# Deeper buffering of the relation-tile loads, with two extra buffers borrowed from the neighbour arena and from the permutation buffer

A Trainium2 kernel in raw Bass, reviewed for correctness before it was run.

## The reference

~~~python
import numpy as np
import jax
import jax.numpy as jnp
def _softmax(x, axis=-1):
    return jax.nn.softmax(x, axis=axis)
def _gelu(x):
    return jax.nn.gelu(x, approximate=True)
def _silu(x):
    return jax.nn.silu(x)
def _sigmoid(x):
    return jax.nn.sigmoid(x)
def _layernorm(x, axis=-1, eps=1e-05):
    m = jnp.mean(x, axis=axis, keepdims=True)
    v = jnp.var(x, axis=axis, keepdims=True)
    return (x - m) / jnp.sqrt(v + eps)
def _scatter_add(tgt, idx, src, axis=0):
    return tgt.at[idx].add(src)
def _segment_sum(src, seg, n):
    return jax.ops.segment_sum(src, seg, n)
kernel_name = 'mk_gnn_preln_d2_gnn_r64_f3a61f'
def setup_inputs(seed: int=0):
    np.random.seed(seed)
    _w = jnp.asarray
    def _rec_inputs():
        import jax
        import jax.numpy as jnp
        _gk = jax.random.key(seed)
        x = -5.025e-05 + 0.9999 * jax.random.normal(jax.random.fold_in(_gk, 1), (100000, 64), jnp.float32)
        src = jax.random.randint(jax.random.fold_in(_gk, 2), (50000,), 0, 100000, jnp.int32)
        dst = jnp.minimum((100000 * jax.random.uniform(jax.random.fold_in(_gk, 3), (50000,)) ** 2.0).astype(jnp.int32), 99999)
        _o = jnp.argsort(dst, stable=True)
        src = src[_o]
        dst = dst[_o]
        edge_attr_64 = -2.25437e-05 + 0.999858 * jax.random.normal(jax.random.fold_in(_gk, 12), (50000, 64), jnp.float32)
        edge_type_32 = jax.random.randint(jax.random.fold_in(_gk, 14), (50000,), 0, 32, jnp.int32)
        return (x, src, dst, edge_attr_64, edge_type_32)
    x, src, dst, edge_attr_64, edge_type_32 = _rec_inputs()
    def _L0_gnn_setup():
        import jax, jax.numpy as jnp
        import numpy as np
        N = 15625
        IN, HID, OUT = (64, 128, 64)
        def _gcn_layer(x, W, b, src, dst, n):
            h = x @ W
            deg = jnp.zeros((n,), x.dtype).at[dst].add(1.0) + 1.0
            dinv = jax.lax.rsqrt(deg)
            norm = dinv[src] * dinv[dst]
            agg = jnp.zeros((n, h.shape[1]), h.dtype).at[dst].add(h[src] * norm[:, None])
            return agg + h * (dinv * dinv)[:, None] + b
        key = jax.random.key(seed)
        k1, k2, k3 = jax.random.split(key, 3)
        x = jax.random.normal(k1, (N, IN), jnp.float32)
        i = jnp.arange(N - 1)
        edge_index = jnp.stack([jnp.concatenate([i, i + 1]), jnp.concatenate([i + 1, i])]).astype(jnp.int64)
        W1 = jax.random.normal(k2, (IN, HID), jnp.float32) * (1.0 / np.sqrt(IN))
        b1 = jnp.zeros((HID,), jnp.float32)
        W2 = jax.random.normal(k3, (HID, OUT), jnp.float32) * (1.0 / np.sqrt(HID))
        b2 = jnp.zeros((OUT,), jnp.float32)
        return {'x': x, 'edge_index': edge_index, 'W1': W1, 'b1': b1, 'W2': W2, 'b2': b2}
    _L0_gnn_all = _L0_gnn_setup()
    _L0_gnn_in = {k: v for k, v in _L0_gnn_all.items() if k in ('W1', 'b1', 'W2', 'b2')}
    del _L0_gnn_all
    def _L1_gnn_setup():
        import jax, jax.numpy as jnp
        import numpy as np
        NEG_SLOPE = 0.01
        N, E, D, R = (100000, 15625, 64, 32)
        key = jax.random.key(seed)
        ks = jax.random.split(key, 8)
        return {'nfeat': jax.random.normal(ks[0], (N, D), dtype=jnp.float32), 'efeat': jax.random.normal(ks[1], (E, D), dtype=jnp.float32), 'src': jax.random.randint(ks[2], (E,), 0, N, dtype=jnp.int32), 'dst': jax.random.randint(ks[3], (E,), 0, N, dtype=jnp.int32), 'etype': jax.random.randint(ks[4], (E,), 0, R, dtype=jnp.int32), 'relation_weight': jax.random.normal(ks[5], (R, D, D), dtype=jnp.float32) * 0.05, 'res_w1': jax.random.normal(ks[6], (D, D), dtype=jnp.float32) * 0.05, 'res_w2': jax.random.normal(ks[7], (D, D), dtype=jnp.float32) * 0.05}
    _L1_gnn_all = _L1_gnn_setup()
    _L1_gnn_in = {k: v for k, v in _L1_gnn_all.items() if k in ('relation_weight', 'res_w1', 'res_w2')}
    del _L1_gnn_all
    return {'x': x, 'src': src, 'dst': dst, 'edge_attr_64': edge_attr_64, 'edge_type_32': edge_type_32, 'L0_gnn_W1': _L0_gnn_in['W1'], 'L0_gnn_b1': _L0_gnn_in['b1'], 'L0_gnn_W2': _L0_gnn_in['W2'], 'L0_gnn_b2': _L0_gnn_in['b2'], 'L1_gnn_relation_weight': _L1_gnn_in['relation_weight'], 'L1_gnn_res_w1': _L1_gnn_in['res_w1'], 'L1_gnn_res_w2': _L1_gnn_in['res_w2']}
def reference(x, src, dst, edge_attr_64, edge_type_32, L0_gnn_W1, L0_gnn_b1, L0_gnn_W2, L0_gnn_b2, L1_gnn_relation_weight, L1_gnn_res_w1, L1_gnn_res_w2):
    import jax
    import jax.numpy as jnp
    def _L0_gnn_ref(x, edge_index, W1, b1, W2, b2):
        import jax, jax.numpy as jnp
        import numpy as np
        N = 15625
        IN, HID, OUT = (64, 128, 64)
        def _gcn_layer(x, W, b, src, dst, n):
            h = x @ W
            deg = jnp.zeros((n,), x.dtype).at[dst].add(1.0) + 1.0
            dinv = jax.lax.rsqrt(deg)
            norm = dinv[src] * dinv[dst]
            agg = jnp.zeros((n, h.shape[1]), h.dtype).at[dst].add(h[src] * norm[:, None])
            return agg + h * (dinv * dinv)[:, None] + b
        src, dst = (edge_index[0], edge_index[1])
        n = x.shape[0]
        h = _gcn_layer(x, W1, b1, src, dst, n)
        h = jax.nn.relu(h)
        out = _gcn_layer(h, W2, b2, src, dst, n)
        return out
    def _L1_gnn_ref(nfeat, efeat, src, dst, etype, relation_weight, res_w1, res_w2):
        import jax, jax.numpy as jnp
        import numpy as np
        NEG_SLOPE = 0.01
        N, D = nfeat.shape
        h = nfeat
        h_proj = jnp.einsum('nd,rde->rne', h, relation_weight)
        t_r = h_proj[etype, src]
        h_r = h_proj[etype, dst]
        att = jnp.sum(t_r * jnp.tanh(h_r + efeat), axis=-1)
        seg_max = jax.lax.stop_gradient(jax.ops.segment_max(att, dst, num_segments=N))
        att_exp = jnp.exp(att - seg_max[dst])
        denom = jax.ops.segment_sum(att_exp, dst, num_segments=N)
        a = att_exp / denom[dst]
        msg = h[src] * a[:, None]
        h_nb = jax.ops.segment_sum(msg, dst, num_segments=N)
        out = jax.nn.leaky_relu((h + h_nb) @ res_w1.T, NEG_SLOPE) + jax.nn.leaky_relu(h * h_nb @ res_w2.T, NEG_SLOPE)
        return out
    edge_index = jnp.stack([src, dst])
    h = jnp.maximum(_layernorm(x, axis=-1), 0.0)
    x = x + _L0_gnn_ref(h, edge_index, L0_gnn_W1, L0_gnn_b1, L0_gnn_W2, L0_gnn_b2)
    h = jnp.maximum(_layernorm(x, axis=-1), 0.0)
    x = x + _L1_gnn_ref(h, edge_attr_64, src, dst, edge_type_32, L1_gnn_relation_weight, L1_gnn_res_w1, L1_gnn_res_w2)
    return x
_drawn_inputs = setup_inputs
def setup_inputs(seed=0):
    import zlib
    import numpy as np
    out = dict(_drawn_inputs(seed))
    spreads = {'L0_gnn_b1': (0.0, 0.1), 'L0_gnn_b2': (0.0, 0.1)}
    factors = {}
    for name, (base, spread) in spreads.items():
        noise = np.random.default_rng([zlib.crc32(name.encode()), seed]).standard_normal(out[name].shape)
        drawn = base * np.exp(spread * noise) if base else spread * noise
        out[name] = jnp.asarray(drawn.astype(out[name].dtype))
    for name, factor in factors.items():
        out[name] = (out[name] * factor).astype(out[name].dtype)
    return out
~~~

## The kernel before

This version passed the check below.

Parts that the change does not touch are left out, as marked.

~~~python
import itertools
from contextlib import ExitStack
import concourse.bass as bass
from concourse import mybir
ALU = mybir.AluOpType
ACT = mybir.ActivationFunctionType
AX = mybir.AxisListType
F32 = mybir.dt.float32
F16 = mybir.dt.float16
I32 = mybir.dt.int32
BF16 = mybir.dt.bfloat16
P = 128
N = 100000
E = 50000
D = 64
HID = 128
R = 32
EPS = 1e-5
MM = 512
CB = 16
BROWS = P * CB
NB = -(-N // BROWS)
NPAD = NB * BROWS
BW = CB * D
TAIL_P = (N - (NB - 1) * BROWS) // CB
TAIL_SPLIT = TAIL_P // 16 * 16
TW = D + 2
KN = NB * CB
KE = 392
EFULL = E // KE
ETAIL = E - EFULL * KE
GT = 14
GE = KE // GT
EPAD = P * KE
ESPLIT = 112
GW = GT * D
SC = GT + 1
DW = D + 1
RG = 4
RW = 3 * D
PART_STEPS = (0, 8, 15, 20, 24, 28)
PARTS = len(PART_STEPS) - 1
PART_COLS = [(KE - GT * PART_STEPS[k + 1], KE - GT * PART_STEPS[k]) for k in range(PARTS)]
PART_TILES = [-(-(hi - lo + R - 1) // RG) * RG for lo, hi in PART_COLS]
PART_TILE0 = [sum(PART_TILES[:k]) for k in range(PARTS + 1)]
KS = PART_TILE0[PARTS]
KH = max(PART_TILES)
NJ = KS // RG
PIECES_FREE = [KE - PART_COLS[k][1] for k in range(PARTS)]
KEY_PAD = 1 << 20
SKIP = 1 << 20
SLOT_SKIP = 1 << 24
FAR = 1e30
TINY = 1e-30
OWN = 5
OWN_EARLY = 12
NBR = 10
QX = 5
Q_STEPS = NB + 3
Q_EARLY = 24
SUM2 = 4
SB = 3
ZW = 1668
ZN = KS * RW // ZW
def after(eng, sem, value):
    if value > 0:
        eng.wait_ge(sem, value)
class Steps:
    def __init__(self, eng, sem):
        self.eng, self.sem, self.n = eng, sem, 0
    def did(self, ins):
        ins.then_inc(self.sem, 1)
        self.n += 1
    def wait(self):
        self.eng.wait_ge(self.sem, self.n)
    def do(self, ins):
        self.did(ins)
        self.wait()
def build(nc, x, src, dst, eattr, etype, w1, b1, w2, b2, relw, rw1, rw2, out):
    with ExitStack() as ctx:
        def sb(name, shape, dt=F32):
            return ctx.enter_context(nc.sbuf_tensor(name, shape, dt))
        def sem(name):
            return ctx.enter_context(nc.semaphore(name))
        def ring(name, n=2):
            return [sem(f"{name}_{k}") for k in range(n)]
        def sems(prefix, names):
            return {k: sem(f"{prefix}_{k}") for k in names.split()}
        node_rows = nc.dram_tensor("input_and_place_by_node", (NPAD, TW), F32).ap()
        g1_t = nc.dram_tensor("g1_by_node_and_edge", (NPAD + EPAD, D), F32).ap()
        h_t = nc.dram_tensor("h_by_node_and_edge", (NPAD + EPAD, D), F32).ap()
        xd_t = nc.dram_tensor("x_of_destination", (EPAD, D), F32).ap()
        a_t = nc.dram_tensor("layer_input_of_destination", (EPAD, D), F32).ap()
        x1d_t = nc.dram_tensor("x1_of_destination", (EPAD, D), F32).ap()
        slot_t = nc.dram_tensor("slot_rows", (P * KS + KE, RW), F32).ap()
        ident = sb("ident", [P, P])
        upper = sb("upper", [P, P])
        ones = sb("ones", [P, P])
# ... lines 99 to 152 left out
        banks = ctx.enter_context(nc.psum_tensor("banks", [P, 8, MM], F32))
        def part(buffer, at, shape, dt=F32):
            n = 1
            for k in shape:
                n *= k
            words = buffer[:, at:at + (n + 1) // 2] if dt in (F16, BF16) else buffer[:, at:at + n]
            words = words if dt == F32 else words.bitcast(dt)
            if len(shape) == 1:
                return words
            if len(shape) == 2:
                return words.rearrange("p (a b) -> p a b", b=shape[1])
            return words.rearrange("p (a b c) -> p a b c", b=shape[1], c=shape[2])
        tx = part(arena, 0, [3, BW])
        tsq = part(arena, 3 * BW, [BW])
# ... lines 167 to 186 left out
        SW = D * SC
# ... lines 188 to 211 left out
        Z0 = (NBR - 6) * GT * TW
        qg1_in = part(work, Z0, [2, BW])
        qx = part(work, Z0 + 2 * BW, [QX, BW])
        qsq = part(work, Z0 + (3 + QX) * BW, [BW])
        qh = part(work, Z0 + (4 + QX) * BW, [2, BW])
        qout = part(work, Z0 + (6 + QX) * BW, [2, BW])
        qht = part(arena, E0 + 11 * GW, [2, MM])
        qlk = part(arena, E0 + 11 * GW + 2 * MM, [2, BW])
        slot_score = [part(spare, 0, [PART_TILES[0]]), part(spare, PART_TILES[0], [PART_TILES[1]])]
        S0 = PART_TILES[0] + PART_TILES[1]
        picked = [part(spare, S0, [KH], F16), part(work, 17536, [KH], F16)]
        lane_hot = part(spare, S0 + KH // 2, [2, 2 * P], BF16)
        L0 = S0 + KH // 2 + 2 * P
        ident_h = part(spare, L0, [P], BF16)
        pieces = part(spare, L0 + P // 2, [3, KH], BF16)
        rest = part(spare, S0 + KH // 2, [KH])
        lanes_t = part(pos, P, [P], BF16)
        tile_no = part(pos, 2 * P, [KH], F16)
        tile_rel = part(tmp_b, 2 * P, [KH], F16)
        perm = part(work, 0, [2, GT, RW])
        rel_sb = part(work, 5376, [R, P])
        slot_w = part(work, 9472, [SB, RG, RW])
        slot_ht = part(work, 11776, [2, MM])
        phd = part(work, 12800, [GW])
        pd1 = part(work, 13696, [SW])
        pmat = part(work, 14656, [SW])
        prun = part(work, 15616, [2, SW])
        slot_z = [part(dsti.bitcast(F32), 0, [RG, D]), part(dinv_e, 0, [RG, D])]
        slot_q = part(tmp_a, 0, [RG, D])
        FW = DW * SC
        fd1 = part(work, 0, [FW])
        fmat = part(work, FW, [FW])
        frun = part(work, 2 * FW, [2, FW])
        fmask = part(work, 4 * FW, [GT, DW])
        F0 = 4 * FW + DW * GT
        fhd = part(work, F0, [2, GW])
        fx1 = part(work, F0 + 2 * GW, [2, GW])
        ftwo = part(work, F0 + 4 * GW, [2 * GW])
        fnb = part(work, F0 + 6 * GW, [GW])
        fhalf = part(work, F0 + 7 * GW, [GW])
        fout = part(work, F0 + 8 * GW, [2, GW])
        ft = part(work, F0 + 10 * GW, [2, MM])
        flk = part(work, F0 + 10 * GW + 2 * MM, [GT, P])
# ... lines 255 to 261 left out
        def cols(ap):
            return ap.rearrange("p (c f) -> p c f", f=D)
        def by_feature(ap):
            return ap.rearrange("p (f t) -> p f t", t=SC)
        def by_column(ap):
            return ap.rearrange("p (f t) -> p t f", t=SC)
        def bank(k, n=1):
            return banks[:, k:k + n, :].rearrange("p a b -> p (a b)")
        def wide(ap, c, f=D):
            return ap.unsqueeze(2).to_broadcast([P, c, f])
        def over_features(ap, f=D):
            return ap.unsqueeze(1).to_broadcast([P, f, ap.shape[1]])
        def b2_over(c):
            return b2_sb[:].unsqueeze(1).to_broadcast([P, c, D])
        def group(g):
            return slice(g * GT, (g + 1) * GT)
        hi_key = pos
        lo_made, hi_made, hot_used = sem("lo_one_hots_made"), sem("hi_one_hots_made"), sem("one_hots_used")
        filled, dst_here, loaded = sem("filled"), sem("destinations_loaded"), sem("inputs_loaded")
        consts, prep, prep_pe, prep_act = sem("pool_steps"), sem("prep_steps"), sem("prep_products"), sem("prep_roots")
        T = sems("t", "steps centered square var std h flat")
        t_in, t_out = ring("t_x_loaded", 3), ring("t_rows_stored")
        Q = sems("q", "turned at h relu u g1 added x1 hn scaled hturned ht o os lk out")
        q_in, q_g1, q_h, q_out = ring("q_loaded", 3), ring("q_g1_stored"), ring("q_h_stored"), ring("q_out_stored")
        got, own_kept = ring("rows_gathered", NBR), ring("own_x_stored", OWN)
        OWN_ALL = [16 * GT * len(range(k, GE, OWN)) if k < OWN else 0 for k in range(NBR)]
        NEAR_ALL = [OWN_ALL[k] + 16 * GT * len(range(k, GE, NBR)) for k in range(NBR)]
        SUM2_ALL = [NEAR_ALL[k] + 16 * GT * len(range(k, GE, SUM2)) for k in range(SUM2)]
        placed = sem("places_sent")
        S = sems("e", "centered square var std self mat d1 run place a turned at h relu u g1")
        e_in, e_a, e_g1s = ring("edges_loaded"), ring("e_a_stored"), ring("e_g1_stored")
        zeroed, counted, sort = sem("slots_zeroed"), sem("relations_counted"), sem("sort_steps")
        G = sems("d", "d1 mat run x1 h")
# ... lines 295 to 297 left out
        C = sems("perm", "mat hs run hf")
        c_ef, c_hd, c_sent = ring("perm_features"), sem("perm_hd_loaded"), ring("perm_sent")
        rel = sems("rel", "turned ht tr z th q score")
        rel_in = ring("rel_loaded", SB)
        pick = sems("pick", "turned lanes spread hot found done split")
        edge_steps = sem("edge_steps")
# ... lines 304 to 306 left out
        N_LOADS = 6 + 9
        ROWS_STORED = [16 * ((NB + 1) // 2), 16 * (NB // 2)]
        OUT_STORED = [16 * ((NB + 1) // 2) + 16, 16 * (NB // 2)]
        EDGE_ROWS = 16 * (GE // 2)
        SENT = 16 * GT * (GE // 2)
        OWN_KEPT = [16 * len(range(k, GE, OWN)) for k in range(OWN)]
        ctx.enter_context(nc.allow_non_contiguous_dma(reason="one number in each partition"))
        block = ctx.enter_context(nc.Block())
        def beside_e(g):
            return range(g * Q_EARLY // GE, (g + 1) * Q_EARLY // GE)
        def beside_d(g):
            late = Q_STEPS - Q_EARLY
            return range(Q_EARLY + g * late // GE, Q_EARLY + (g + 1) * late // GE)
        def all_landed(eng, signals, counts):
            for q, signal in enumerate(signals):
                eng.wait_ge(signal, counts[q] if isinstance(counts, list) else counts)
        def own_here(eng, g):
            eng.wait_ge(got[g % OWN], 16 * GT * (g // OWN + 1))
        def near_here(eng, g):
            eng.wait_ge(got[g % NBR], OWN_ALL[g % NBR] + 16 * GT * (g // NBR + 1))
        def sum2_here(eng, g):
            eng.wait_ge(got[g % SUM2], NEAR_ALL[g % SUM2] + 16 * GT * (g // SUM2 + 1))
        def neighbours_here(eng, s):
            eng.wait_ge(got[s % 3], SUM2_ALL[s % 3] + 16 * GT * (s // 3 + 1))
        def nodes_done(eng):
            all_landed(eng, q_g1, ROWS_STORED)
            all_landed(eng, q_h, ROWS_STORED)
            all_landed(eng, q_out, OUT_STORED)
        def step_part(s):
            return max(k for k in range(PARTS) if PART_STEPS[k] <= s)
        def part_of(j):
            return max(k for k in range(PARTS) if PART_TILE0[k] <= j * RG)
        def pair_of(k, n):
            return (KE - PART_COLS[k][1]) // 2 + n
        def i_column(k, i):
            return PART_COLS[k][0] // 2 + i - pair_of(k, 0)
        def spread_work():
            runs, room = [[] for _ in range(GE + 1)], 0.0
            left = [(k, kind, cost, n) for k in range(PARTS)
                    for kind, cost, n in (("score", 2.9, PART_TILES[k] // RG), ("pick", 1.0, (PART_COLS[k][1] - PART_COLS[k][0]) // 2))]
            at = 0
            for s in range(GE + 1):
                room = 30.0 if s < PART_STEPS[-2] else 35.0
                while left and s >= PART_STEPS[left[0][0] + 1] or left and s == GE:
                    k, kind, cost, n = left[0]
                    take = min(n - at, max(int(room / cost), 0)) if s < GE else n - at
                    if take == 0:
                        break
                    runs[s].append((kind, k, at, at + take))
                    room, at = room - cost * take, at + take
                    if at == n:
                        left, at = left[1:], 0
            return runs
        work_at = spread_work()
        @block.vector
        def _(dve):
            v = nc.vector
            tt, ts, stt = v.tensor_tensor, v.tensor_scalar, v.scalar_tensor_tensor
# ... lines 365 to 378 left out
            o.do(v.tensor_copy(key[:], dsti[:]))
            o.do(ts(dsafe[:], key[:, 0:KE], float(N - 1), None, ALU.min))
            at_step["safe destinations"] = o.n
            o.did(ts(tmp_a[:, 0:KE].bitcast(I32), dsti[:, 0:KE], 4, P - 1, ALU.logical_shift_right, ALU.bitwise_and))
# ... lines 383 to 392 left out
            o.did(ts(tmp_b[:, 0:KE], key[:, 0:KE], key[:, 0:1], None, ALU.is_equal))
            o.did(ts(diag, ident[:], key[:, 0:1], None, ALU.mult))
            at_step["first keys"] = o.n
            o.wait()
            o.did(tt(hm[:, 0:KE - 1], tmp_b[:, 0:KE - 1], tmp_b[:, 1:KE], ALU.subtract))
            o.did(v.tensor_copy(hm[:, KE - 1:KE], tmp_b[:, KE - 1:KE]))
            o.did(v.tensor_reduce(fix_s[:, 3:4], tmp_b[:, 0:KE], AX.X, ALU.add))
            o.did(tt(fix_s[:, 0:1], key[:, KE:KE + 1], key[:, 0:1], ALU.is_equal))
            o.did(ts(last_i[:], key[:, KE - 1:KE], float(N - 1), None, ALU.min))
            o.wait()
            o.do(tt(tmp_b[:, 0:KE], goes_on[:], tmp_b[:, 0:KE], ALU.max))
            o.did(stt(out=outi[:], in0=tmp_b[:, 0:KE], scalar=float(SKIP), in1=key[:, 0:KE], op0=ALU.mult, op1=ALU.add))
            o.did(stt(out=fix_i[:], in0=fix_s[:, 0:1], scalar=float(SKIP), in1=key[:, 0:1], op0=ALU.mult, op1=ALU.add))
# ... lines 406 to 471 left out
            def t_centre(b):
                st = t_stat[:, b % 2]
                xin = tx[:, b % 3]
                dve.wait_ge(t_in[b % 3], 16 * (b // 3 + 1) + (16 if b == NB - 1 else 0))
                ot.do(v.tensor_reduce(st[:, 0, :], cols(xin), AX.X, ALU.add))
                ot.do(ts(st[:, 1, :], st[:, 0, :], 1.0 / D, None, ALU.mult))
# ... lines 478 to 483 left out
            def t_rows(b):
# ... lines 485 to 490 left out
                stt(out=trows[:, b % 2, :, 0:D], in0=cols(tx[:, b % 3]), scalar=0.0, in1=wide(st[:, 4, :], CB),
                    op0=ALU.max, op1=ALU.mult).then_inc(T["h"], 1)
            def step_t(b):
                if b > 0:
# ... lines 495 to 501 left out
            def q_x1(b):
                x1 = qx[:, b % QX]
                dve.wait_ge(q_in[b % 3], 32 * (b // 3 + 1) + (16 if b == NB - 1 else 0))
                link(tt(x1, qg1_in[:, b % 2], x1, ALU.add), Q["added"], b + 1)
                tt(cols(x1), cols(x1), b2_over(CB), ALU.add).then_inc(Q["x1"], 1)
# ... lines 507 to 522 left out
            def leaky(to, of):
                return stt(out=to, in0=of, scalar=0.01, in1=of, op0=ALU.mult, op1=ALU.max)
            def leaky_of(to, made, copied):
                return stt(out=to, in0=made, scalar=0.01, in1=copied, op0=ALU.mult, op1=ALU.max)
            def q_result(b):
# ... lines 528 to 563 left out
            def e_self(g):
# ... lines 565 to 568 left out
                stt(out=cols(eself), in0=cols(exd[:, g % 2]), scalar=0.0, in1=wide(st[:, 5, :], GT),
                    op0=ALU.max, op1=ALU.mult).then_inc(S["self"], 1)
            def e_g1(g):
                dve.wait_ge(S["u"], 2 * (g + 1))
# ... lines 573 to 688 left out
            def d_h_rows(g):
# ... lines 690 to 693 left out
                stt(out=cols(dh[:, g % 2]), in0=cols(dxc), scalar=0.0, in1=wide(st[:, 4, :], GT),
                    op0=ALU.max, op1=ALU.mult).then_inc(G["h"], 1)
            def step_d(g):
                q = g % 2
# ... lines 698 to 739 left out
            fo.do(v.reciprocal(fix_s[:, 9:10], fix_s[:, 11:12]))
            fo.did(ts(fix_h[:], fix_c[:], 0.0, fix_s[:, 9:10], ALU.max, ALU.mult))
            at_step["fix h"] = fo.n
            slots_found(0)
            all_landed(dve, d_h, EDGE_ROWS)
            nodes_done(dve)
            oc = oe
            oc.do(v.memset(rel_sb, 0.0))
            at_step["zero"] = oc.n
            oc.did(v.memset(by_feature(pmat)[:, :, GT:SC], 0.0))
            oc.did(v.tensor_copy(ident_h, ident[:]))
            oc.wait()
            at_step["c mat"] = oc.n
            dve.wait_ge(fix["sent"], 16 * 3)
            def step_c(s):
                g, q = GE - 1 - s, s % 2
                dve.wait_ge(c_hd, 16 * (s + 1))
                after(dve, C["run"], s)
                oc.did(tt(by_column(pd1)[:, 0:GT, :], cols(phd), wide(ends[:, group(g)], GT), ALU.mult))
                later = by_feature(prun[:, 1 - q])[:, :, 0] if s else h_last[:]
                oc.did(v.tensor_copy(by_feature(pd1)[:, :, GT], later))
                oc.wait()
                dve.wait_ge(C["mat"], s + 1)
                after(dve, C["hf"], s - 1)
                v.tensor_tensor_scan(out=prun[:, q][:, ::-1], data0=pmat[:, ::-1], data1=pd1[:, ::-1], initial=0.0,
                                     op0=ALU.mult, op1=ALU.add).then_inc(C["run"], 1)
            def rel_z(j):
                s, q = j % SB, j % 2
                dve.wait_ge(rel_in[s], 16 * (j // SB + 1))
                dve.wait_ge(rel["tr"], j + 1)
                made = bank(2 + j % 3).rearrange("p (k f) -> p k f", f=P)
                tt(slot_z[q], made[:, :, D:P], slot_w[:, s, :, 0:D], ALU.add).then_inc(rel["z"], 1)
            def rel_score(j):
                q = j % 2
                made = bank(2 + j % 3).rearrange("p (k f) -> p k f", f=P)
                k = part_of(j)
                at = j * RG - PART_TILE0[k]
                dve.wait_ge(rel["th"], j + 1)
                after(dve, rel["score"], j)
                link(tt(slot_q, slot_z[q], made[:, :, 0:D], ALU.mult), rel["q"], j + 1)
                v.tensor_reduce(slot_score[k % 2][:, at:at + RG], slot_q, AX.X, ALU.add).then_inc(rel["score"], 1)
            def rel_some(lo, hi, between):
                for j in range(lo, hi):
                    if j == lo:
                        rel_z(j)
                    if j + 1 < hi:
                        rel_z(j + 1)
                    between(j - lo)
                    rel_score(j)
            def scores_split(k):
                score, n = slot_score[k % 2], PART_TILES[k]
                dve.wait_ge(rel["score"], PART_TILE0[k + 1] // RG)
                after(dve, pick["done"], PIECES_FREE[k])
                hi, mid, low = [pieces[:, u, 0:n] for u in range(3)]
# ... lines 794 to 810 left out
            def pick_some(k, lo, hi, between):
                first = pair_of(k, lo)
                if lo == 0:
                    scores_split(k)
                for i in range(first, first + hi - lo):
                    if i == first:
                        lanes_hot(i)
                    if i + 1 < first + hi - lo:
                        lanes_hot(i + 1)
                    between(i - first)
                    scores_picked(k, i)
            def sort_next(s, lo, hi, of):
                k = step_part(s) + 1
                if k == PARTS:
                    return
                first, steps = PART_STEPS[k - 1], PART_STEPS[k] - PART_STEPS[k - 1] - 2
                n = s - first - 1
                if n == -1:
                    for r in range(lo * R // of, hi * R // of):
# ... lines 830 to 836 left out
            def follow(s):
                n = sum(hi - lo for _, _, lo, hi in work_at[s])
                done = 0
                if s < GE and step_part(s) + 1 < PARTS and s - 1 in PART_STEPS:
                    sort_starts(step_part(s) + 1)
                for kind, k, lo, hi in work_at[s]:
# ... lines 843 to 845 left out
                    if kind == "score":
                        rel_some(PART_TILE0[k] // RG + lo, PART_TILE0[k] // RG + hi, between)
                    else:
                        pick_some(k, lo, hi, between)
                    done += hi - lo
# ... lines 851 to 872 left out
            at_step["last segments"] = o.n
            dve.wait_ge(prep_pe, 5 + PARTS)
            last_keys = bank(6)[:, 0:P]
            for n, k in enumerate((0, KE - 1)):
# ... lines 877 to 958 left out
        def _(sp):
# ... lines 960 to 1012 left out
            def step_q(k):
# ... lines 1014 to 1018 left out
                if k >= 3:
                    b = k - 3
                    sp.wait_ge(Q["out"], b + 1)
                    for lo, hi in ((0, TAIL_SPLIT), (TAIL_SPLIT, TAIL_P)) if b == NB - 1 else ((0, P),):
                        load(node_block(out, b, lo, hi), qout[lo:hi, b % 2], q_out[b % 2])
            lanes = slot_t[0:P * KS, :].rearrange("(l s) w -> l (s w)", l=P)
# ... lines 1025 to 1077 left out
            def load_features(s):
                g, q = GE - 1 - s, s % 2
                after(sp, c_sent[q], 16 * GT * (s // 2))
                for lo, hi in ((0, ESPLIT), (ESPLIT, EFULL)):
                    load(perm[lo:hi, q, :, 0:D], by_edge[lo:hi, g * GT:(g + 1) * GT, :], c_ef[q])
                left = min(GT, ETAIL - g * GT)
                if left > 0:
                    at = EFULL * KE + g * GT
                    load(perm[EFULL:P, q, 0:left, 0:D], eattr[at:at + left, :].unsqueeze(0), c_ef[q])
            def load_hd(s):
                after(sp, C["run"], s)
                load(phd, edge_group(hd_t, GE - 1 - s), c_hd)
            nodes_done(sp)
            load_features(0)
            load_features(1)
            all_landed(sp, d_h, EDGE_ROWS)
            sp.wait_ge(fix["sent"], 32)
            load_hd(0)
            sp.wait_ge(edge_steps, at_step["zero"])
            relations = relw.rearrange("r d e -> d r e")
            load(rel_sb[0:D, :, 0:D], relations, loaded)
            load(rel_sb[D:P, :, D:P], relations, loaded)
            slots = slot_t[0:P * KS, :].rearrange("(l s) w -> l s w", l=P)
            def load_slots(j):
                after(sp, rel["z"], j - SB + 1)
                load(slot_w[:, j % SB], slots[:, j * RG:(j + 1) * RG, :], rel_in[j % SB])
            def load_tiles(s, first):
                for kind, k, lo, hi in work_at[s]:
                    if kind == "score":
                        if lo == 0 and first:
                            for q in range(2):
                                sp.wait_ge(c_sent[q], 16 * GT * len(range(q, PART_STEPS[k + 1], 2)))
                        for j in range(lo, min(lo + SB, hi)) if first else range(lo + SB, hi):
                            load_slots(PART_TILE0[k] // RG + j)
            for s in range(GE):
                if s + 1 < GE:
                    load_hd(s + 1)
                if s > 0:
                    load_tiles(s - 1, False)
                load_tiles(s, True)
                if s + 2 < GE:
                    load_features(s + 2)
            load_tiles(GE - 1, False)
            load_tiles(GE, True)
            load_tiles(GE, False)
            def load_f(g):
                after(sp, f["two"], 2 * (g - 1))
                load(fhd[:, g % 2], edge_group(hd_t, g), f_in[g % 2])
                after(sp, f["out"], g - 1)
                load(fx1[:, g % 2], edge_group(x1d_t, g), f_in[g % 2])
            all_landed(sp, d_x1, EDGE_ROWS)
            sp.wait_ge(rel["score"], NJ)
            for g in range(GE):
                load_f(g)
        @block.gpsimd
        def _(pool):
# ... lines 1134 to 1137 left out
            pool.wait_ge(filled, 6)
            pool.affine_select(out=ident[:], in_=ones[:], compare_op=ALU.is_equal, fill=0.0, base=0,
                               pattern=[[1, P]], channel_multiplier=-1).then_inc(consts, 1)
            pool.affine_select(out=upper[:], in_=ones[:], compare_op=ALU.is_gt, fill=0.0, base=0,
# ... lines 1142 to 1203 left out
            def get_neighbours(s):
                g = GE - 1 - s
                for k in range(GT):
                    t = g * GT + k
                    (gather_slowly if s - 2 > PART_STEPS[1] else gather)(arena[:, t * D:(t + 1) * D], h_t, m_idx[:, t:t + 1],
                                                                         got[s % 3])
            def send_rows(s):
                g, q = GE - 1 - s, s % 2
                pool.wait_ge(c_ef[q], features_here(s))
                pool.wait_ge(C["hs"], s + 1)
                pool.wait_ge(C["hf"], s + 1)
                for k in range(GT):
                    t = g * GT + k
                    scatter_all(slot_t, slot_row[:, t:t + 1], perm[:, q, k, :], c_sent[q])
            for s in range(3):
                get_neighbours(s)
            pool.wait_ge(zeroed, 16 * ZN)
            for s in range(GE):
                if s in PART_STEPS:
                    pool.wait_ge(sort, at_step[f"slot rows {step_part(s)}"])
                send_rows(s)
                if s + 3 < GE:
                    get_neighbours(s + 3)
            for g in range(GE):
                pool.wait_ge(f["out"], g + 1)
                for k in range(GT):
                    t = g * GT + k
                    scatter(out, outi[:, t:t + 1], fout[:, g % 2, k * D:(k + 1) * D], N - 1, f_sent[g % 2])
            pool.wait_ge(fix["ve"], at_step["fix out"])
            scatter(out, fix_i[:, 0:1], fix_out[:], N - 1, fix["sent"])
            all_landed(pool, f_sent, SENT)
            pool.wait_ge(fix["sent"], 16 * 4)
        @block.scalar
        def _(act):
            copy, activation = nc.scalar.copy, nc.scalar.activation
            act.wait_ge(prep, at_step["degrees"])
            activation(tmp_b[:, 0:KE], tmp_a[:, 0:KE], ACT.Sqrt).then_inc(prep_act, 1)
            activation(fix_s[:, 8:9], fix_s[:, 6:7], ACT.Sqrt).then_inc(prep_act, 1)
            act.wait_ge(prep, at_step["node degrees"])
            activation(root, root, ACT.Sqrt).then_inc(prep_act, 1)
            def step_t(b):
                if 1 <= b <= NB:
                    st = t_stat[:, (b - 1) % 2]
# ... lines 1247 to 1257 left out
            QN = 2 * NB
# ... lines 1259 to 1420 left out
            def c_rows(s):
# ... lines 1422 to 1425 left out
                act.wait_ge(C["run"], s + 1)
                copy(perm[:, q, :, 2 * D:RW], by_column(prun[:, q])[:, 0:GT, :]).then_inc(C["hf"], 1)
            def rel_turned(j):
                act.wait_ge(rel["turned"], j + 1)
                after(act, rel["tr"], j - 1)
                copy(slot_ht[:, j % 2], bank(j % 2)).then_inc(rel["ht"], 1)
            def rel_tanh(j):
                act.wait_ge(rel["z"], j + 1)
                after(act, rel["q"], j - 1)
                activation(slot_z[j % 2], slot_z[j % 2], ACT.Tanh).then_inc(rel["th"], 1)
            def rel_some(lo, hi):
                for j in range(lo, hi):
# ... lines 1438 to 1514 left out
        def _(pe):
            matmul, transpose = nc.tensor.matmul, nc.tensor.transpose
            pe.wait_ge(consts, 6)
            pe.wait_ge(prep, at_step["first keys"])
            matmul(bank(0)[:, 0:P], ones[:], diag, start=True, stop=True).then_inc(prep_pe, 1)
            pe.wait_ge(prep, at_step["carry"])
# ... lines 1521 to 1532 left out
            transpose(bank(2)[:, 0:P], res_in, ident[:])
            transpose(bank(2)[:, P:2 * P], fix_two, ident[:]).then_inc(prep_pe, 1)
            pe.wait_ge(prep, at_step["weights"])
            QN = 2 * NB
# ... lines 1537 to 1555 left out
            def q_h_turn(n):
# ... lines 1557 to 1559 left out
                for k in range(4):
                    ins = transpose(bank(1)[:, k * P:(k + 1) * P], qh[:, b % 2, half + k * P:half + (k + 1) * P], ident[:])
                ins.then_inc(Q["hturned"], 1)
            def q_residual(n):
# ... lines 1564 to 1584 left out
            def e_turn(g, c):
                after(pe, S["at"], 2 * g + c)
                for k in range(4 - c):
                    at = (8 * c + 2 * k) * D
                    ins = transpose(bank(0)[:, k * P:(k + 1) * P], ea[:, g % 2, at:at + P], ident[:])
                ins.then_inc(S["turned"], 1)
            def e_hidden(g, c):
# ... lines 1592 to 1617 left out
                matmul(bank(to)[:, 0:width], carry[:], last_run[:, 0:width], start=True, stop=True).then_inc(fix["pe"], 1)
            pe.wait_ge(S["at"], 2 * GE)
            carried(0, D, 0)
            pe.wait_ge(fix["ve"], at_step["fix a"])
            transpose(bank(0)[0:D, P:2 * P], fix_two[:, 0:D], ident[:]).then_inc(fix["pe"], 1)
            pe.wait_ge(fix["act"], 1)
            pe.wait_ge(S["relu"], 2 * GE)
            matmul(bank(2)[:, 0:P], w1_sb[0:D, :], fix_t[0:D, :], start=True, stop=True).then_inc(fix["pe"], 1)
            pe.wait_ge(fix["act"], 2)
            matmul(bank(3)[:, 0:D], fix_hid, w2_sb[:], start=True, stop=True).then_inc(fix["pe"], 1)
            def relation_totals(k):
                pe.wait_ge(counted, (k + 1) * R)
                matmul(bank(7)[:, 384:384 + R], ones[:], cnt[:, 0, :], start=True, stop=True)
                matmul(bank(7)[:, 384 + R:384 + 2 * R], upper[:], cnt[:, 0, :], start=True, stop=True).then_inc(prep_pe, 1)
            pe.wait_ge(S["g1"], 2 * GE)
            relation_totals(0)
            for k in range(Q_EARLY, Q_STEPS):
                step_q(k)
            pe.wait_ge(Q["os"], QN)
            carried(0, D, 1)
            def rel_turn(j):
                pe.wait_ge(rel_in[j % SB], 16 * (j // SB + 1))
                after(pe, rel["ht"], j - 1)
                for k in range(RG):
                    ins = transpose(bank(j % 2)[:, k * P:(k + 1) * P], slot_w[:, j % SB, k, D:RW], ident[:])
                ins.then_inc(rel["turned"], 1)
            number_regs = [pe.alloc_register(f"tile_relation_{k}") for k in range(RG)]
            def rel_project(j):
                q = j % 2
                pe.load(number_regs, tile_reli[0:1, j * RG:(j + 1) * RG])
                number = [pe.snap(reg, min_val=0, max_val=R - 1) for reg in number_regs]
                pe.wait_ge(rel["ht"], j + 1)
                after(pe, rel["q"], j - 2)
                flat = rel_sb.rearrange("p r f -> p (r f)")
                for k in range(RG):
                    at, w = slice(k * P, (k + 1) * P), bass.ds(number[k] * P, P)
                    ins = matmul(bank(2 + j % 3)[:, at], slot_ht[:, q, at], flat[:, w], start=True, stop=True)
                ins.then_inc(rel["tr"], 1)
            pe.wait_ge(loaded, 16 * (N_LOADS + 2))
            pe.wait_ge(fix["ve"], at_step["fix h"])
            def rel_some(lo, hi):
                for j in range(lo, hi):
                    if j == lo:
                        rel_turn(j)
                    if j + 1 < hi:
                        rel_turn(j + 1)
# ... lines 1664 to 1681 left out
            def pick_some(k, lo, hi):
                first, (at, end) = pair_of(k, lo), PART_COLS[k]
                if lo == 0:
                    after(pe, pick["hot"], first)
                    transpose(bank(6)[0:end - at, 0:P], relf[:, at:end], ident[:]).then_inc(pick["turned"], 1)
                    pe.wait_ge(pick["lanes"], k + 1)
                    pe.wait_ge(pick["split"], 5 * (k + 1))
                for i in range(first, first + hi - lo):
                    if i == first:
                        spread_lanes(k, i)
                    if i + 1 < first + hi - lo:
                        spread_lanes(k, i + 1)
                    find_scores(k, i)
            for s in range(GE + 1):
                for kind, k, lo, hi in work_at[s]:
                    if kind == "score":
                        if lo == 0:
                            pe.wait_ge(sort, at_step[f"tiles {k}"])
                        rel_some(PART_TILE0[k] // RG + lo, PART_TILE0[k] // RG + hi)
                    else:
                        pick_some(k, lo, hi)
                if s < GE and s in PART_STEPS and step_part(s) + 1 < PARTS:
                    after(pe, pick["done"], 2 * sum(hi - lo for w in work_at[:s + 1] for kind, _, lo, hi in w if kind == "pick"))
                    relation_totals(step_part(s) + 1)
            pe.wait_ge(edge_steps, at_step["last segments"])
# ... lines 1707 to 1709 left out
            def f_turn(g, c):
                n = 4 * g + c
                pe.wait_ge(f["two"], 2 * (g + 1))
                after(pe, f["t"], n - 1)
                for k in range(min(4, GT - 4 * c)):
                    at = (4 * c + k) * P
                    ins = transpose(bank(c % 2)[:, k * P:(k + 1) * P], ftwo[:, at:at + P], ident[:])
                ins.then_inc(f["turned"], 1)
            def f_residual(g, c):
                n = 4 * g + c
                pe.wait_ge(f["t"], n + 1)
                after(pe, f["os"], n - 3)
                for k in range(min(4, GT - 4 * c)):
                    at = slice(k * P, (k + 1) * P)
                    ins = matmul(bank(2 + c)[:, at], ft[:, c % 2, at], res_sb[:], start=True, stop=True)
# ... lines 1725 to 1739 left out
            pe.wait_ge(fix["ve"], at_step["fix operands"])
            transpose(bank(1)[:, 0:P], fix_two, ident[:]).then_inc(fix["pe"], 1)
            pe.wait_ge(fix["act"], 4)
            matmul(bank(3)[:, 0:P], fix_t, res_sb[:], start=True, stop=True).then_inc(fix["pe"], 1)
_INS = ["x", "src", "dst", "edge_attr_64", "edge_type_32", "L0_gnn_W1", "L0_gnn_b1", "L0_gnn_W2", "L0_gnn_b2",
        "L1_gnn_relation_weight", "L1_gnn_res_w1", "L1_gnn_res_w2"]
def kernel(**inputs):
# ... lines 1747 to 1752 left out
    for name in _INS:
        a = _np.ascontiguousarray(inputs[name])
        arrays[f"in_{name}"] = a
        args.append(nc.dram_tensor(f"in_{name}", a.shape, _mybir.dt.from_np(a.dtype), kind="ExternalInput").ap())
    args.append(nc.dram_tensor("result", (N, D), F32, kind="ExternalOutput").ap())
# ... lines 1758 to 1760 left out
~~~

## The change

The relation scoring stage reads slot tiles from DRAM through a ring of three SBUF buffers. The change widens the ring to five so that loads run further ahead of the tensor engine, without allocating more SBUF. For the first three parts the two extra buffers lie at the bottom of `arena`, which the neighbour gathers fill last. For the last part they lie in `perm`, which is free once every row has been sent. The fourth part keeps three buffers, and Pool holds back its last two gathers until the borrowed arena words are finished with.

~~~diff
--- before.py
+++ after.py
@@ -58,9 +58,10 @@
 QX = 5
 Q_STEPS = NB + 3
 Q_EARLY = 24
 SUM2 = 4
-SB = 3
+SB = 5
+SB_FEW = 3
 ZW = 1668
 ZN = KS * RW // ZW
 def after(eng, sem, value):
     if value > 0:
@@ -229,9 +230,11 @@
         tile_no = part(pos, 2 * P, [KH], F16)
         tile_rel = part(tmp_b, 2 * P, [KH], F16)
         perm = part(work, 0, [2, GT, RW])
         rel_sb = part(work, 5376, [R, P])
-        slot_w = part(work, 9472, [SB, RG, RW])
+        slot_few = part(work, 9472, [SB_FEW, RG, RW])
+        slot_early = part(arena, 0, [SB - SB_FEW, RG, RW])
+        slot_late = part(work, 0, [SB - SB_FEW, RG, RW])
         slot_ht = part(work, 11776, [2, MM])
         phd = part(work, 12800, [GW])
         pd1 = part(work, 13696, [SW])
         pmat = part(work, 14656, [SW])
@@ -339,8 +342,21 @@
         def pair_of(k, n):
             return (KE - PART_COLS[k][1]) // 2 + n
         def i_column(k, i):
             return PART_COLS[k][0] // 2 + i - pair_of(k, 0)
+        EARLY = PARTS - 2
+        def tile_buffers(k):
+            return SB_FEW if k == EARLY else SB
+        def tile_buffer(j):
+            k = part_of(j)
+            return (j - PART_TILE0[k] // RG) % tile_buffers(k)
+        tiles_loaded = [sum(tile_buffer(i) == tile_buffer(j) for i in range(j + 1)) for j in range(NJ)]
+        held_until = [max([i + 1 for i in range(j) if tile_buffer(i) == tile_buffer(j)], default=0) for j in range(NJ)]
+        def slot_tiles(j):
+            b = tile_buffer(j)
+            if b < SB_FEW:
+                return slot_few[:, b]
+            return (slot_early if part_of(j) < EARLY else slot_late)[:, b - SB_FEW]
         def spread_work():
             runs, room = [[] for _ in range(GE + 1)], 0.0
             left = [(k, kind, cost, n) for k in range(PARTS)
                     for kind, cost, n in (("score", 2.9, PART_TILES[k] // RG), ("pick", 1.0, (PART_COLS[k][1] - PART_COLS[k][0]) // 2))]
@@ -763,13 +779,13 @@
                 after(dve, C["hf"], s - 1)
                 v.tensor_tensor_scan(out=prun[:, q][:, ::-1], data0=pmat[:, ::-1], data1=pd1[:, ::-1], initial=0.0,
                                      op0=ALU.mult, op1=ALU.add).then_inc(C["run"], 1)
             def rel_z(j):
-                s, q = j % SB, j % 2
-                dve.wait_ge(rel_in[s], 16 * (j // SB + 1))
+                q = j % 2
+                dve.wait_ge(rel_in[tile_buffer(j)], 16 * tiles_loaded[j])
                 dve.wait_ge(rel["tr"], j + 1)
                 made = bank(2 + j % 3).rearrange("p (k f) -> p k f", f=P)
-                tt(slot_z[q], made[:, :, D:P], slot_w[:, s, :, 0:D], ALU.add).then_inc(rel["z"], 1)
+                tt(slot_z[q], made[:, :, D:P], slot_tiles(j)[:, :, 0:D], ALU.add).then_inc(rel["z"], 1)
             def rel_score(j):
                 q = j % 2
                 made = bank(2 + j % 3).rearrange("p (k f) -> p k f", f=P)
                 k = part_of(j)
@@ -1098,17 +1114,17 @@
             load(rel_sb[0:D, :, 0:D], relations, loaded)
             load(rel_sb[D:P, :, D:P], relations, loaded)
             slots = slot_t[0:P * KS, :].rearrange("(l s) w -> l s w", l=P)
             def load_slots(j):
-                after(sp, rel["z"], j - SB + 1)
-                load(slot_w[:, j % SB], slots[:, j * RG:(j + 1) * RG, :], rel_in[j % SB])
+                after(sp, rel["z"], held_until[j])
+                load(slot_tiles(j), slots[:, j * RG:(j + 1) * RG, :], rel_in[tile_buffer(j)])
             def load_tiles(s, first):
                 for kind, k, lo, hi in work_at[s]:
                     if kind == "score":
                         if lo == 0 and first:
                             for q in range(2):
                                 sp.wait_ge(c_sent[q], 16 * GT * len(range(q, PART_STEPS[k + 1], 2)))
-                        for j in range(lo, min(lo + SB, hi)) if first else range(lo + SB, hi):
+                        for j in range(lo, min(lo + tile_buffers(k), hi)) if first else range(lo + tile_buffers(k), hi):
                             load_slots(PART_TILE0[k] // RG + j)
             for s in range(GE):
                 if s + 1 < GE:
                     load_hd(s + 1)
@@ -1221,8 +1237,10 @@
             for s in range(GE):
                 if s in PART_STEPS:
                     pool.wait_ge(sort, at_step[f"slot rows {step_part(s)}"])
                 send_rows(s)
+                if s + 3 == GE - 2:
+                    pool.wait_ge(rel["z"], PART_TILE0[EARLY] // RG)
                 if s + 3 < GE:
                     get_neighbours(s + 3)
             for g in range(GE):
                 pool.wait_ge(f["out"], g + 1)
@@ -1635,12 +1653,12 @@
                 step_q(k)
             pe.wait_ge(Q["os"], QN)
             carried(0, D, 1)
             def rel_turn(j):
-                pe.wait_ge(rel_in[j % SB], 16 * (j // SB + 1))
+                pe.wait_ge(rel_in[tile_buffer(j)], 16 * tiles_loaded[j])
                 after(pe, rel["ht"], j - 1)
                 for k in range(RG):
-                    ins = transpose(bank(j % 2)[:, k * P:(k + 1) * P], slot_w[:, j % SB, k, D:RW], ident[:])
+                    ins = transpose(bank(j % 2)[:, k * P:(k + 1) * P], slot_tiles(j)[:, k, D:RW], ident[:])
                 ins.then_inc(rel["turned"], 1)
             number_regs = [pe.alloc_register(f"tile_relation_{k}") for k in range(RG)]
             def rel_project(j):
                 q = j % 2
~~~

## The check

The check is the build for the chip, then a run in the instruction-level simulator with its race detector on. The run must end, and the outputs must be finite and agree with the reference within bounds. The ways it can end:

A. it passes
B. a data race: two accesses to the same memory (SBUF, PSUM or DRAM) that nothing orders, a PSUM bank conflict among them
C. a semaphore race: a wait that different increments can meet, or an increment or clear that is not ordered with a wait and can change what the wait sees
D. deadlock or hang: instructions wait on each other for ever, whether the build finds the cycle, the simulator stops, or the run times out
E. NaN or inf turns up in an output or on the way
F. wrong values: finite, but they differ from the reference by more than the check allows
G. a read of memory that was never written or still holds another tile's data, or an access out of bounds
H. the build refuses the kernel: no space, an operand or instruction that the hardware rules do not allow, or a check of the builder such as low-precision accumulation
I. the chip stops the program with an error

## The review, before the run

**Geometry.** `PART_TILES` is 144, 132, 104, 88, 88. In tiles of `RG` = 4 that is 36, 33, 26, 22, 22, so the parts start at j = 0, 36, 69, 95, 117 and `NJ` = 139. `EARLY` is 3. Parts 0–2 and 4 use five buffers; part 3 uses three.

**Arena overlap.** `slot_early` covers arena words 0–1535. `get_neighbours(s)` writes group g = 27 − s. s = 25 writes words 1792–2687, s = 26 writes 896–1791 and s = 27 writes 0–895. Only the last two overlap. The guard `if s + 3 == GE - 2` fires at s = 23, before gather 26, and waits for `PART_TILE0[EARLY] // RG` = 95 z steps, which is every tile of parts 0–2. z(j) follows the tile's DMA and `rel["tr"]`, which follows `ht` and the transposes. All readers are therefore covered.

**Perm overlap.** `slot_late` is words 0–1535 of `perm[:, 0]`. Part 4's first load waits for `c_sent` over `PART_STEPS[5]` = 28 steps on both rings, so all scatters out of `perm` have landed. Pool sent them only after `c_ef`, `hs` and `hf`, so earlier writes are ordered too. F-stage buffers reuse these words. The shown F loads wait for `rel["score"]` = `NJ`, and ScalarE's last `rel_tanh` already waits for z = `NJ`.

**Semaphore counts.** Each j is loaded once and adds 16 to `rel_in[tile_buffer(j)]`. `tiles_loaded[j]` counts the same buffer index up to and including j, and PE and DVE both use it. `held_until[j]` makes a load wait for z of the previous holder, so each semaphore has at most one load in flight. Part changes work out:
- j = 36 waits for z 36, because j = 35 also used buffer 0.
- j = 95 waits for 95.
- j = 117 waits for 117.
- j = 120 and 121 wait for 93 and 94 in a different memory, which is merely conservative.

**Deadlock in SP.** `load_tiles(s, True)` now issues up to five loads. A cycle through SP would need a wait on a tile, or on another load, that SP issues later. Working through `spread_work`, the score runs are:
- part 0: s = 8–11, with 10, 10, 10, 6 tiles
- part 1: s = 15–18, with 10, 10, 10, 3
- part 2: s = 20–22, with 10, 10, 6
- part 3: s = 24–25, with 12, 10
- part 4: s = 28, with 22

No step holds two score runs. In a run that continues a part, the last load of a full first batch waits for z of tile j0 − 1, exactly as the old ring did, and that tile was issued just before by `load_tiles(s - 1, False)`. The three-tile run at s = 18 leaves an empty second range.

**Deadlock at Pool.** z = 95 needs tile 94, which SP loads at iteration 23 after `load_hd(24)`. That needs `step_c(23)` and, through `load_features(24)`, the send of step 22. Pool has already sent step 23 and gathered through step 25 when it blocks. Nothing before z 95 needs gather 26.

**Least trust: earlier tenants of arena words 0–1535.** E and D buffers also lie in `arena`, and part of that layout is not shown. SP first writes there at s = 8. By then it has `nodes_done`, `d_h`, `fix["sent"]` and eight steps of `c_sent`. The `d_x1` stores are not visibly awaited. The old gathers overwrote the whole arena with no later wait in their loop, so any such wait must precede that loop, and `c_sent` carries it to SP. Scratch living there during the permutation steps would also conflict, but nothing shown suggests any.

**Other checks.**
- Shapes from `slot_tiles(j)` equal the old `[RG, RW]` views.
- `slot_few` ends at 11776, where `slot_ht` starts.
- Slots are fully zeroed before the sends, so there are no unwritten reads.
- Two more semaphores stay under the 256 on the core given in the overview page of the Trainium skill, of which some are reserved.
- The arithmetic is unchanged.

Chances: A 86%, B 5%, C 1%, D 4%, E 0.5%, F 1.5%, G 1%, H 0.8%, I 0.2%.

Forecast: A

## The result

The version passed the check. It also gave the right result on a Trainium2 chip.

## Why

The check passed with its race detector on, and the result on a Trainium2 chip was right. No run with a guard left out is shown, so what is said below of a missing guard or of another choice is not run.

**Semaphore counts.** The buffer index restarts at 0 with each part, and the ring goes from five buffers to three and back, so dividing j by the ring size no longer gives the load count. The change counts instead: `tiles_loaded` sums the loads of the same buffer index up to j, and `held_until` gives the z count of the last earlier tile in that index. Both readers use the count, as in `pe.wait_ge(rel_in[tile_buffer(j)], 16 * tiles_loaded[j])`.

Tile 36 opens part 1 and is the ninth load of buffer 0, so the wait is for 144. Had `16 * (j // SB + 1)` been kept, it would have been 128, which the load of tile 35 already meets. The tile could then have been read before its own load landed.

**Reuse of one buffer.** `after(sp, rel["z"], held_until[j])` names only the VectorE reader. It covers the tensor engine too: `rel_z` waits for `rel["tr"]`, whose product waits for `rel["ht"]`, which follows the transposes of `slot_tiles(j)`. It also leaves at most one load in flight per `rel_in` semaphore.

**Arena against gathers.** `slot_early` is words 0 to 1535. Gather s writes group 27 − s, so gather 26 writes 896 to 1791 and gather 27 writes 0 to 895; gathers 0 to 25 stay at 1792 or above. Pool waits at s = 23 for `PART_TILE0[EARLY] // RG`, which is 95, and this is every tile of parts 0 to 2.

Guarding only gather 27 would have left gather 26 free to write words 896 to 1535 of buffer 4 while tile 93 might still be unread.

**Why that wait ends.** In Pool's order, `send_rows(23)` stands before the wait, and gather 26 and `send_rows(24)` stand after it. Tile 94 is the last tile that z = 95 needs. SP issues it in iteration 23, after `load_features(24)` and `load_hd(24)`. The first needs the send of step 22, which Pool has passed; the second needs scan 23, and Pool issued the gather of that step at s = 20.

Giving part 3 the arena buffers and raising the wait to 117 would have closed a cycle. SP issues the later tiles of step 24 only after `load_features(26)`, which needs `send_rows(24)`, and that stands after Pool's wait. `return SB_FEW if k == EARLY else SB` avoids both this and the overlap.

**Permutation buffer.** `slot_late` is words 0 to 1535 of `work`, inside `perm[:, 0]`. Before part 4's first load SP waits for `c_sent[q]` over `PART_STEPS[k + 1]` = 28 steps on both rings, so every scatter out of `perm` has landed. Tiles 120 and 121 have `held_until` 93 and 94, for the other memory; the `c_sent` wait is what protects the new one.

**SP's own order.** In step 9, for example, the first batch is tiles 10 to 14. Tile 14 waits for z = 10, which needs tile 9, and `load_tiles(s - 1, False)` issues that before. The old ring reached the same z = 10 at tile 12, so the deeper batch adds no stricter wait there.

**Not settled by the printed code.** Which E- and D-stage buffers used arena words 0 to 1535, and which wait orders their last access before SP's first `slot_early` load at step 8, is not fully visible. The race detector's pass shows that run had no unordered access there; it does not say which semaphore carries the order.

## On a chip

One right result on the chip covers only the timings of that run. The Trainium skill's "DMA: Bandwidth & Descriptors" page says two DMAs in flight on one semaphore can let a wait pass early; by the code, `held_until` keeps each `rel_in` semaphore to one load in flight.

## The review in hindsight

The forecast was right. The deciding steps were the word ranges of gathers 26 and 27 set against the Pool guard, and the trace showing that nothing before z = 95 needs gather 26.

One step was weaker than it read: "The old gathers overwrote the whole arena with no later wait in their loop, so any such wait must precede that loop". The loop does contain waits. `send_rows` waits for `c_ef`, `C["hs"]` and `C["hf"]`, and the loop itself waits for `sort`. The old gather 26 came after `send_rows(23)`, while the new loads into the same words begin after only eight sends. An ordering gained between those points would have served the old gather and not the new load. The review rightly gave this place the least trust, but the argument did not close it; the race detector's pass did, for the run made.

## What to carry to other kernels

When a ring borrows memory from another stage, list the word ranges of every later writer and check that the guard stands before the first one that overlaps, not merely before the last. When the ring's depth changes between phases, count loads per buffer instead of dividing the index, and check what protects the new memory where a buffer index moves to another address. For each added wait, place it in its engine's order and confirm that nothing standing after it is needed to reach the awaited value. An early borrower also needs its own ordering against earlier tenants, since an old writer that came later may have gained its ordering on the way.
